# A change to a kernel

A Trainium2 kernel in raw Bass. Each change is traced through the code before it is run; then its result is given, and at the end why.

## The inputs

From the reference program:

~~~python
kernel_name = 'mk_rec_standalone_d1_rec_r8_a6f00c'
_drawn_inputs = setup_inputs
def setup_inputs(seed: int=0):
    np.random.seed(seed)
    _w = jnp.asarray
    def _rec_inputs():
        import jax
        import jax.numpy as jnp
        _rk = jax.random.key(seed)
        r_sequence_ids = jax.random.randint(jax.random.fold_in(_rk, 1), (1024, 200), 35, 109962, jnp.int32)
        return r_sequence_ids
    r_sequence_ids = _rec_inputs()
    def _L0_rec_setup():
        import jax, jax.numpy as jnp
        import numpy as np
        N_ITEMS = 12500
        HIDDEN = 512
        BATCH = 64
        SEQ = 200
        key = jax.random.key(seed)
        k1, k2, k3 = jax.random.split(key, 3)
        sequence_ids = jax.random.randint(k1, (BATCH, SEQ), 0, 13750, dtype=jnp.int64 if jax.config.jax_enable_x64 else jnp.int32)
        emb_table = jax.random.normal(k2, (N_ITEMS, HIDDEN), dtype=jnp.float32) * 0.02
        proj_w = jax.random.normal(k3, (HIDDEN, N_ITEMS), dtype=jnp.float32) * 0.02
        proj_b = jnp.zeros((N_ITEMS,), dtype=jnp.float32)
        return {'sequence_ids': sequence_ids, 'emb_table': emb_table, 'proj_w': proj_w, 'proj_b': proj_b}
    _L0_rec_all = _L0_rec_setup()
    _L0_rec_in = {k: v for k, v in _L0_rec_all.items() if k in ('emb_table', 'proj_w', 'proj_b')}
    del _L0_rec_all
    return {'r_sequence_ids': r_sequence_ids, 'L0_rec_emb_table': _L0_rec_in['emb_table'], 'L0_rec_proj_w': _L0_rec_in['proj_w'], 'L0_rec_proj_b': _L0_rec_in['proj_b']}
def setup_inputs(seed=0):
    import zlib
    import numpy as np
    out = dict(_drawn_inputs(seed))
    spreads = {'L0_rec_proj_b': (0.0, 0.1)}
    factors = {'L0_rec_emb_table': 2.918, 'L0_rec_proj_w': 2.914}
    for name, (base, spread) in spreads.items():
        noise = np.random.default_rng([zlib.crc32(name.encode()), seed]).standard_normal(out[name].shape)
        drawn = base * np.exp(spread * noise) if base else spread * noise
        out[name] = jnp.asarray(drawn.astype(out[name].dtype))
    for name, factor in factors.items():
        out[name] = (out[name] * factor).astype(out[name].dtype)
    return out
~~~

## The kernel

This version passes the check below. Lines that stand in the diff are not repeated here, as marked.

~~~python
import concourse.bass as bass
# ... lines 2 to 8 stand in the diff
    P = 128
    USERS, SEQ = ids.shape
    ITEMS, HID = table.shape
    TILES = USERS // P
    K = HID // P
    TOP = 8
    BW = 500
    NB = ITEMS // BW
    BACK = 2
    TURNS = TOP // BACK
    ROUNDS = 5
    SORTED = ROUNDS * TOP
# ... lines 21 to 40 stand in the diff
    for q in range(LOADS):
        for t in range(1, TILES):
            if JOIN[t] == q:
                steps += [(x, t, 1) for x in range(start[t], q)]
        here = [t for t in range(TILES) if JOIN[t] <= q < start[t] + NB]
        steps.append((q, here[0], len(here)))
    units = [(q, first + m) for q, first, n in steps for m in range(n)]
    UNITS = len(units)
    assert UNITS == TILES * NB
    first_unit = [min(r for r, (x, _) in enumerate(units) if x == q) for q in range(LOADS)]
    last_unit = [max(r for r, (x, _) in enumerate(units) if x == q) for q in range(LOADS)]
    joined = [min(r for r, (_, x) in enumerate(units) if x == t) for t in range(TILES)]
    stores, at = [], 0
    for q, first, n in steps:
        for m in range(0, n, GROUP):
            stores.append((at + m, q, first + m, min(GROUP, n - m)))
# ... lines 57 to 63 stand in the diff
    out_view = out.rearrange("(m p) n -> p m n", p=P)
    ids_view = ids.rearrange("(m p) s -> p m s", p=P)
    bias_view = bias.rearrange("(b n) -> b n", n=BW)
    ctx = ExitStack()
    with ctx:
        def sb(name, shape, dt):
            return ctx.enter_context(nc.sbuf_tensor(name, shape, dt))
        def sem(name):
            return ctx.enter_context(nc.semaphore(name))
# ... lines 73 to 80 stand in the diff
        limit = sb("limit", [P, MORE], I32)
        over = sb("over", [P, TILES, MORE], F32)
        ones = sb("ones", [P, 1], F32)
        zero = sb("zero", [P, 1], F32)
        hit = sb("hit", [1, TILES, MORE], F32)
        rounds_f = sb("rounds_f", [1, 2 * TILES], F32)
        need = sb("need", [1, 2 * TILES], I32)
        many = sb("many", [P, 2 * TILES], BF16)
        fits = sb("fits", [P, TILES], F32)
        misses = sb("misses", [P, TILES], F32)
        rest = sb("rest", [P, TILES], BF16)
        before = sb("before", [P, TILES], F32)
        through = sb("through", [P, TILES], F32)
        ones_b = sb("ones_b", [P, P], BF16)
        earlier = sb("earlier", [P, P], BF16)
        slot_row = sb("slot_row", [P, P], I32)
# ... lines 97 to 109 stand in the diff
        mean = sb("mean", [P, HID], F32)
        ident = sb("ident", [P, P], F32)
        mean_hi = sb("mean_hi", [P, TILES, K * P], F32R)
        mean_lo = sb("mean_lo", [P, TILES, K * P], F32R)
        fb_key = sb("fb_key", [P, SEQ + AGAIN], F32)
        fb_top = sb("fb_top", [P, TOP], F32)
        fb_index = sb("fb_index", [P, TOP], U32)
        fb_rows = sb("fb_rows", [P, BACK, HID], F32)
        w_raw = sb("w_raw", [P, RAW, K, BW], F32)
        w_hi = sb("w_hi", [P, SPLIT, K, BW], F32R)
        w_lo = sb("w_lo", [P, SPLIT, K, BW], F32R)
        bias_sb = sb("bias_sb", [P, BIAS, BW], F32)
        stage = sb("stage", [P, STAGE, GROUP, BW], F32)
        valid = stage[:].rearrange("p g m n -> p (g m n)")[:, 0:TILES * SEQ].rearrange("p (t s) -> p t s", t=TILES)
        acc = ctx.enter_context(nc.psum_tensor("acc", [P, BANKS, 512], F32))
        turned = ctx.enter_context(nc.psum_tensor("turned", [P, K * P], F32))
        sums = ctx.enter_context(nc.psum_tensor("sums", [P, HID], F32))
        overs = sums[0:1]
        s_ids0 = sem("first_ids_loaded")
        s_ids = sem("ids_loaded")
        s_const = sem("constants_set")
        s_ident = sem("identity_built")
        s_sort = sem("sort_steps")
        s_index = sem("index_ready")
        s_totals = sem("totals_summed")
        s_before = sem("places_summed")
        s_select = sem("select_steps")
        s_listed = sem("rests_listed")
        s_placed = sem("places_ready")
        s_slot = sem("slot_steps")
        s_rest_index = sem("rest_index_ready")
        s_rest_zeroed = sem("rest_rows_zeroed")
        s_rest_rows = sem("rest_rows_gathered")
        s_rest = sem("rests_summed")
        s_rest_mean = sem("rest_means_ready")
        s_count = sem("count_steps")
        s_overs = sem("overs_summed")
# ... lines 147 to 153 stand in the diff
        s_mean_lo = sem("mean_lo_ready")
        s_fb = [sem(f"branch_steps{t}") for t in range(TILES)]
        s_fb_go = sem("branch_index_ready")
        s_fb_rows = sem("branch_rows_gathered")
        s_pool_passed = sem("pool_passed")
        s_dve_passed = sem("dve_passed")
        s_raw = [sem(f"w_loaded{i}") for i in range(RAW)]
        s_bias = [sem(f"bias_loaded{i}") for i in range(BIAS)]
        s_w_hi = sem("w_hi_ready")
        s_w_lo = sem("w_lo_ready")
        s_product = sem("products_done")
        s_moved = sem("banks_freed")
        s_stored = [sem(f"stored{i}") for i in range(STAGE)]
        block = ctx.enter_context(nc.Block())
        def further(engine, t):
            return (engine.value_load(need[0:1, t + TILES:t + TILES + 1], min_val=0, max_val=MORE),
                    engine.value_load(need[0:1, t:t + 1], min_val=0, max_val=MORE * TILES))
        @block.sync
        def _(sp):
            def load_w(q):
                if q >= RAW:
                    sp.wait_ge(s_w_lo, q - RAW + 1)
                sp.dma_start(w_raw[:, q % RAW], w_view[:, :, bass.ts(q % NB, BW)]).then_inc(s_raw[q % RAW], 16)
            def load_bias(q):
                if q >= BIAS:
                    sp.wait_ge(s_moved, last_unit[q - BIAS] + 1)
                sp.dma_start(bias_sb[:, q % BIAS],
                             bias_view[q % NB:q % NB + 1].to_broadcast([P, BW])).then_inc(s_bias[q % BIAS], 16)
            def store(g):
                r, q, first, n = stores[g]
                sp.wait_ge(s_moved, r + n)
                sp.dma_start(out_view[:, first:first + n, bass.ts(q % NB, BW)],
                             stage[:, g % STAGE, 0:n]).then_inc(s_stored[g % STAGE], 16)
            sp.dma_start(ids_sb[:, 0], ids_view[:, 0]).then_inc(s_ids0, 16)
            sp.dma_start(ids_sb[:, 1:], ids_view[:, 1:]).then_inc(s_ids, 16)
            for q in range(RAW):
                load_w(q)
            for q in range(BIAS):
                load_bias(q)
            for q in range(RAW, SPLIT + RAW):
                load_w(q)
            for r in range(UNITS):
                for g in range(len(stores)):
                    if stores[g][0] + stores[g][3] - 1 == r:
                        store(g)
                for q in range(SPLIT + RAW, LOADS):
                    if split_due[q - RAW] == r:
                        load_w(q)
                for q in range(BIAS, LOADS):
                    if last_unit[q - BIAS] == r:
                        load_bias(q)
            for i in range(STAGE):
                sp.wait_ge(s_stored[i], 16 * len(range(i, len(stores), STAGE)))
        @block.gpsimd
        def _(pool):
            def alone():
                pool.sem_inc(s_pool_passed, 1)
            pool.memset(ident[:], 0.0).then_inc(s_ident, 1)
            pool.wait_ge(s_ident, 1)
            pool.affine_select(out=ident[:], in_=ident[:], compare_op=ALU.not_equal, fill=1.0, base=0,
                               pattern=[[-1, P]], channel_multiplier=1).then_inc(s_ident, 1)
            pool.iota(limit[:], pattern=[[TOP, MORE]], base=FAST, channel_multiplier=0).then_inc(s_ident, 1)
            pool.iota(slot_row[:], pattern=[[1, P]], base=0, channel_multiplier=0).then_inc(s_ident, 1)
            pool.iota(slot_col[:], pattern=[[1, 1]], base=0, channel_multiplier=1).then_inc(s_ident, 1)
            pool.memset(ones_b[:], 1.0).then_inc(s_ident, 1)
            pool.wait_ge(s_ident, 6)
            pool.affine_select(out=earlier[:], in_=ones_b[:], compare_op=ALU.is_ge, fill=0.0, base=-1,
                               pattern=[[1, P]], channel_multiplier=-1).then_inc(s_ident, 1)
            def gather(dst, column):
                return pool.indirect_dma_start(
                    out=dst, out_offset=None, in_=table,
                    in_offset=bass.IndirectOffsetOnAxis(ap=column, axis=0),
                    bounds_check=ITEMS - 1, oob_is_err=False)
            for t in range(TILES):
                for j in range(FAST):
                    c = FAST * t + j
                    if j == REST_AT:
# ... lines 231 to 237 stand in the diff
                        pool.wait_ge(s_zeroed, c // CH + 1)
# ... lines 239 to 245 stand in the diff
                    with pool.Fori(0, rounds) as r:
                        for turn in range(TURNS):
                            pool.wait_ge(s_fb_go, TURNS * (rounds_before + r) + (turn + 1))
                            alone()
                            for c in range(BACK):
                                gather(fb_rows[:, c], fb_index[:, BACK * turn + c:BACK * turn + c + 1]).then_inc(
                                    s_fb_rows, 16)
        @block.scalar
        def _(act):
# ... lines 255 to 261 stand in the diff
                if q >= SPLIT:
                    act.wait_ge(s_product, last_unit[q - SPLIT] + 1)
                act.wait_ge(s_raw[q % RAW], 16 * (q // RAW + 1))
                nc.scalar.activation(w_hi[:, q % SPLIT], w_raw[:, q % RAW], ACT.Copy).then_inc(s_w_hi, 1)
            def mean_high(t):
                act.wait_ge(s_turned, t + 1)
                nc.scalar.activation(mean_hi[:, t], turned[:], ACT.Copy).then_inc(s_mean_hi, 1)
            def clear_rest(t):
                if t:
                    act.wait_ge(s_rest, t)
# ... lines 272 to 280 stand in the diff
            ring = ROWS // CH
            for g in range(ring):
                clear(g)
            clear_rest(0)
            w_high(0)
            w_high(1)
# ... lines 287 to 315 stand in the diff
                dve.sem_inc(s_dve_passed, 1)
            def keys(dst, t, step, at):
                dve.tensor_scalar(shift[:], ids_sb[:, t], 0.0, float(ITEMS), ALU.is_lt, ALU.mult).then_inc(step, 1)
                dve.wait_ge(step, at + 1)
                dve.tensor_tensor(dst, shift[:], ids_sb[:, t], ALU.add).then_inc(step, 1)
                dve.wait_ge(step, at + 2)
                dve.tensor_scalar(dst, dst, 0.0, -1.0, ALU.max, ALU.mult).then_inc(step, 1)
                dve.wait_ge(step, at + 3)
                dve.tensor_scalar(dst, dst, float(ITEMS), 0.0, ALU.add, ALU.max).then_inc(step, 1)
                dve.wait_ge(step, at + 4)
            def sort(t, r):
# ... lines 327 to 336 stand in the diff
            def add_further(t):
                rounds, rounds_before = further(dve, t)
                with dve.If(rounds > 0):
                    keys(fb_key[:, 0:SEQ], t, s_fb[t], 0)
                    at = KEY_OPS
                    for r in range(LISTED // TOP):
                        dve.max(fb_top[:], fb_key[:, 0:SEQ]).then_inc(s_fb[t], 1)
                        dve.wait_ge(s_fb[t], at + 2 * r + 1)
                        dve.match_replace(fb_key[:, 0:SEQ], fb_top[:], fb_key[:, 0:SEQ], -1.0).then_inc(s_fb[t], 1)
                        dve.wait_ge(s_fb[t], at + 2 * r + 2)
                    at += 2 * (LISTED // TOP) + 1
                    dve.tensor_copy(fb_key[:, SEQ:], fb_top[:, TOP - AGAIN:]).then_inc(s_fb[t], 1)
                    dve.wait_ge(s_fb[t], at)
                    per_round = 2 * TURNS + 2
                    with dve.Fori(0, rounds) as r:
                        step = per_round * r + at
                        dve.max(fb_top[:], fb_key[:]).then_inc(s_fb[t], 1)
                        dve.wait_ge(s_fb[t], step + 1)
                        alone()
                        dve.match_replace(fb_key[:], fb_top[:], fb_key[:], -1.0).then_inc(s_fb[t], 1)
                        dve.tensor_scalar(fb_index[:], fb_top[:], -1.0, float(ITEMS), ALU.mult, ALU.add)
                        for turn in range(TURNS):
                            dve.memset(fb_rows[:], 0.0).then_inc(s_fb_go, 1)
                            done = TURNS * (rounds_before + r) + (turn + 1)
                            dve.wait_ge(s_fb_rows, 16 * BACK * done)
                            for c in range(BACK):
                                dve.tensor_tensor(sums[:], sums[:], fb_rows[:, c], ALU.add).then_inc(s_fb[t], 1)
                                dve.wait_ge(s_fb[t], step + (2 + BACK * turn + c + 1))
                            alone()
            def add_column(c):
# ... lines 367 to 384 stand in the diff
                dve.tensor_scalar(rank[:], turned[:, PLACE:PLACE + 1], -1.0, own_slot[:], ALU.mult, ALU.add).then_inc(s_slot, 1)
                dve.wait_ge(s_slot, 3 * t + 1)
                dve.scalar_tensor_tensor(chosen[:], slots[:, 0:REST], rank[:], turned[:, VALUES:VALUES + REST],
                                         ALU.is_equal, ALU.mult).then_inc(s_slot, 1)
# ... lines 389 to 398 stand in the diff
                dve.wait_ge(s_rest_mean, t + 1)
                dve.scalar_tensor_tensor(mean[:], sums[:], inv_count[:, t:t + 1], rest_mean[:], ALU.mult,
                                         ALU.add).then_inc(s_mean, 1)
            def mean_low(t):
                dve.wait_ge(s_mean_hi, t + 1)
                dve.tensor_tensor(mean_lo[:, t], turned[:], mean_hi[:, t].bitcast(F32), ALU.subtract).then_inc(
# ... lines 405 to 412 stand in the diff
                if r == first_unit[q]:
                    dve.wait_ge(s_bias[q % BIAS], 16 * (q // BIAS + 1))
                if r == stores[g][0] and g >= STAGE:
                    dve.wait_ge(s_stored[g % STAGE], 16 * (g // STAGE))
                dve.wait_ge(s_product, r + 1)
                dve.tensor_tensor(stage[:, g % STAGE, r - stores[g][0]], acc[:, r % BANKS, 0:BW],
                                  bias_sb[:, q % BIAS], ALU.add).then_inc(s_moved, 1)
            dve.memset(zero[:], 0.0).then_inc(s_const, 1)
            dve.memset(ones[:], 1.0).then_inc(s_const, 1)
            dve.wait_ge(s_ids0, 16)
            for r in range(ROUNDS):
                sort(0, r)
            dve.wait_ge(s_ids, 16)
            dve.tensor_scalar(valid, ids_sb[:], float(ITEMS), None, ALU.is_lt).then_inc(s_count, 1)
            dve.wait_ge(s_count, 1)
            dve.tensor_reduce(count[:], valid, AX.X, ALU.add).then_inc(s_count, 1)
            dve.wait_ge(s_count, 2)
            dve.tensor_scalar(many[:, 0:TILES], count[:], -float(FAST), 0.0, ALU.add, ALU.max).then_inc(s_count, 1)
            dve.tensor_scalar(many[:, TILES:], count[:], float(SORTED), None, ALU.is_gt).then_inc(s_count, 1)
            dve.tensor_scalar(count1[:], count[:], 1.0, None, ALU.max).then_inc(s_count, 1)
            dve.wait_ge(s_ident, 7)
            dve.tensor_tensor(over[:], count[:].rearrange("p (t o) -> p t o", o=1).to_broadcast([P, TILES, MORE]),
                              limit[:].rearrange("p (o r) -> p o r", o=1).to_broadcast([P, TILES, MORE]),
                              ALU.is_gt).then_inc(s_count, 1)
            dve.tensor_copy(slots[:], slot_row[:])
            dve.tensor_copy(own_slot[:], slot_col[:])
            dve.wait_ge(s_count, 5)
            dve.reciprocal(inv_count[:], count1[:]).then_inc(s_count, 1)
            dve.wait_ge(s_totals, 1)
            dve.tensor_scalar(misses[:], turned[:, TOTALS + TILES:TOTALS + 2 * TILES], 0.5, None, ALU.is_lt).then_inc(s_count, 1)
            dve.wait_ge(s_count, 8)
            dve.scalar_tensor_tensor(fits[:], turned[:, TOTALS:TOTALS + TILES], P + 0.5, misses[:], ALU.is_lt,
                                     ALU.mult).then_inc(s_count, 1)
            dve.wait_ge(s_count, 9)
            dve.tensor_tensor(rest[:], many[:, 0:TILES], fits[:], ALU.mult).then_inc(s_count, 1)
            dve.tensor_scalar(misses[:], fits[:], -1.0, 1.0, ALU.mult, ALU.add).then_inc(s_count, 1)
            dve.wait_ge(s_overs, 1)
            dve.tensor_scalar(hit[:].rearrange("o t r -> o (t r)"), overs[0:1, 0:TILES * MORE], 1.0, None,
                              ALU.min).then_inc(s_count, 1)
            dve.wait_ge(s_before, 1)
            dve.tensor_copy(before[:], turned[:, BEFORE:BEFORE + TILES]).then_inc(s_count, 1)
            dve.wait_ge(s_count, 13)
            dve.tensor_tensor(through[:], before[:], rest[:], ALU.add).then_inc(s_count, 1)
            dve.wait_ge(s_count, 14)
            choose(0)
# ... lines 458 to 499 stand in the diff
                    mean_low(joined.index(r + TURN_AHEAD + 1))
        @block.tensor
        def _(pe):
            def turn(t):
                pe.wait_ge(s_mean, t + 1)
                if t:
                    pe.wait_ge(s_mean_lo, t)
                for k in range(K):
                    last = nc.tensor.transpose(turned[:, k * P:(k + 1) * P], mean[:, k * P:(k + 1) * P], ident[:])
# ... lines 509 to 530 stand in the diff
            nc.tensor.matmul(turned[:, TOTALS:TOTALS + 2 * TILES], ones_b[:], many[:], start=True, stop=True).then_inc(s_totals, 1)
            nc.tensor.matmul(overs[0:1, 0:TILES * MORE], ones[:], over[:].rearrange("p t r -> p (t r)"),
                             start=True, stop=True).then_inc(s_overs, 1)
            pe.wait_ge(s_count, 10)
# ... lines 535 to 550 stand in the diff
                    pe.wait_ge(s_mean_lo, t + 1)
                if r == first_unit[q]:
                    pe.wait_ge(s_w_lo, q + 1)
                if r >= BANKS:
                    pe.wait_ge(s_moved, r - BANKS + 1)
                bank = acc[:, r % BANKS, 0:BW]
                for k in range(K):
                    hi, lo = (x[:, t, k * P:(k + 1) * P] for x in (mean_hi, mean_lo))
                    high, low = (x[:, q % SPLIT, k] for x in (w_hi, w_lo))
                    nc.tensor.matmul(bank, hi, high, start=k == 0, stop=False)
                    nc.tensor.matmul(bank, hi, low, start=False, stop=False)
                    last = nc.tensor.matmul(bank, lo, high, start=False, stop=k == K - 1)
                last.then_inc(s_product, 1)
_INS = ["r_sequence_ids", "L0_rec_emb_table", "L0_rec_proj_w", "L0_rec_proj_b"]
def kernel(**inputs):
    import numpy as _np
    import concourse.bacc as _bacc
    from concourse import mybir as _mybir
    from concourse.bass_utils import run_bass_kernel_spmd as _run
    nc = _bacc.Bacc("TRN2", target_bir_lowering=False, num_devices=1)
    arrays, args = {}, []
    for name in _INS:
        a = _np.ascontiguousarray(inputs[name])
        arrays[f"in_{name}_dram"] = a
        args.append(nc.dram_tensor(f"in_{name}_dram", a.shape, _mybir.dt.from_np(a.dtype), kind="ExternalInput").ap())
    shape = (arrays["in_r_sequence_ids_dram"].shape[0], arrays["in_L0_rec_proj_w_dram"].shape[1])
    args.append(nc.dram_tensor("out_0_dram", shape, _mybir.dt.float32, kind="ExternalOutput").ap())
    mean_embedding_projection(nc, *args)
    r = _run(nc, [arrays], core_ids=[0])
    return r.results[0]["out_0_dram"]
~~~

## The check

Each version is built for the chip and then run in the instruction-level simulator with its race detector on. The run must end, and the outputs must be finite and agree with the reference within bounds. A version can fail by a data race, a semaphore race, a deadlock, NaN or inf, wrong values, a read of memory that it has not written, or a refusal by the build. The simulator fills memory that was never written with NaN and refuses most reads of bytes that still belong to an earlier tile. The race detector takes semaphore waits and drains, with what follows from them, as order. Queue order serves between TensorE's matmuls and transposes, except in the row-tile case below; on another engine it does not order a compute instruction's write after an earlier compute instruction's read, whatever the distance. It also counts as data races, when nothing orders them, two engines on one PSUM bank and 32-partition quadrant, reads included; two matmuls from different row tiles of one tiling mode into one bank and quadrant; and two Pool instructions in which different Q7 cores both read or both write the same 16 partitions, the cores being counted from each operand's start partition. A wait on an engine's compute instruction covers its earlier compute instructions. Most reads of SBUF or PSUM bytes last written under another tensor's name are refused, padding included.

## Change 1, to the kernel above

~~~diff
--- before.py
+++ after.py
@@ -2,7 +2,7 @@
 from concourse import mybir
 from contextlib import ExitStack
 def mean_embedding_projection(nc, ids, table, proj, bias, out, FAST=26,
-                              JOIN=(0, 11, 16, 20, 23, 25, 27, 29)):
+                              JOIN=(0, 8, 12, 15, 18, 20, 22, 24)):
     F32, F32R, BF16 = mybir.dt.float32, mybir.dt.float32r, mybir.dt.bfloat16
     I32, U32 = mybir.dt.int32, mybir.dt.uint32
     ALU, ACT, AX = mybir.AluOpType, mybir.ActivationFunctionType, mybir.AxisListType
@@ -21,20 +21,21 @@
     REST = SORTED - FAST
     REST_AT = 18
     LISTED = -(-FAST // TOP) * TOP
-    RAW, SPLIT, BIAS, ROWS, LISTS, BANKS = 2, 5, 4, 12, 2, 6
+    RAW, SPLIT, BIAS, ROWS, PLACED, BANKS = 2, 5, 4, 12, 2, 6
     CH = 2
+    ON_PE = 2
     COLS = FAST * TILES
     GROUP, STAGE = 2, 6
     AGAIN = LISTED - FAST
     MORE = -(-(SEQ - FAST) // TOP)
     KEY_OPS = 4
     SORT_OPS = KEY_OPS + 2 * ROUNDS
-    SORT_NEXT, SELECT_NEXT, LIST_NEXT, SLOTS_NEXT = (1, 3, 5, 7, 9), 11, 16, 21
-    SPLIT_FIRST = (0, 2, 4, 7, 10)
-    TURN_AHEAD, MEAN_AHEAD, REST_AHEAD, SUM_AHEAD = 2, 4, 5, 6
+    SORT_FIRST, SORT_AHEAD = 4, 2
+    SORT_NEXT, SELECT_NEXT = (3, 7, 11, 15, 19), 23
+    TURN_AHEAD, MEAN_AHEAD, REST_AHEAD, SUM_AHEAD = 1, 3, 3, 3
     VALUES, PLACE, TOTALS, BEFORE = P, P + REST, 2 * P, 2 * P + 2 * TILES
     assert NB * BW == ITEMS and FAST % CH == 0 and ROWS % CH == 0 and STAGE * GROUP * BW >= TILES * SEQ
-    assert len(SORT_NEXT) == ROUNDS and len(SPLIT_FIRST) == SPLIT and PLACE < TOTALS
+    assert len(SORT_NEXT) == ROUNDS and PLACE < TOTALS and SORT_FIRST == ON_PE + SORT_AHEAD
     start = [max(0, q - (SPLIT - 1)) if t else 0 for t, q in enumerate(JOIN)]
     LOADS = start[-1] + NB
     steps = []
@@ -57,7 +58,7 @@
         at += n
     def column_due(c):
         t, j = divmod(c, FAST)
-        begin, end = max(0, joined[t - 1] - MEAN_AHEAD + 1), joined[t] - SUM_AHEAD
+        begin, end = (joined[t - 1] - MEAN_AHEAD + 1, joined[t] - SUM_AHEAD) if t >= ON_PE else (2, joined[t] - 2)
         return begin + (end - begin) * j // (FAST - 1)
     split_due = [None] * SPLIT + [min(last_unit[q - SPLIT] + 1, first_unit[q] - 1) for q in range(SPLIT, LOADS)]
     w_view = proj.rearrange("(k p) n -> p k n", p=P)
@@ -73,8 +74,8 @@
         ids_sb = sb("ids_sb", [P, TILES, SEQ], I32)
         shift = sb("shift", [P, SEQ], F32)
         key = sb("key", [P, SEQ], F32)
-        top = sb("top", [P, SORTED], F32)
-        index = sb("index", [P, LISTS, SORTED], U32)
+        top = sb("top", [P, TILES, SORTED], F32)
+        index = sb("index", [P, TILES, SORTED], U32)
         count = sb("count", [P, TILES], F32)
         count1 = sb("count1", [P, TILES], F32)
         inv_count = sb("inv_count", [P, TILES], F32)
@@ -97,13 +98,12 @@
         slot_col = sb("slot_col", [P, 1], I32)
         slots = sb("slots", [P, P], F32)
         own_slot = sb("own_slot", [P, 1], F32)
-        below = sb("below", [P, P], F32)
         select = sb("select", [P, P], F32)
-        placed = sb("placed", [P, LISTS, P], F32)
+        placed = sb("placed", [P, PLACED, P], F32)
         rank = sb("rank", [P, 1], F32)
         chosen = sb("chosen", [P, REST], F32)
         value = sb("value", [P, 1], F32)
-        rest_index = sb("rest_index", [P, LISTS], U32)
+        rest_index = sb("rest_index", [P, TILES], U32)
         rest_rows = sb("rest_rows", [P, HID], F32)
         rest_mean = sb("rest_mean", [P, HID], F32)
         rows = sb("rows", [P, ROWS, HID], F32)
@@ -147,7 +147,9 @@
         s_need = sem("needs_ready")
         s_zeroed = sem("groups_zeroed")
         s_rows = [sem(f"rows_gathered{i}") for i in range(ROWS)]
+        s_added = sem("columns_added_by_tensor")
         s_summed = sem("columns_summed")
+        s_cleared = sem("sums_cleared")
         s_mean = sem("means_ready")
         s_turned = sem("means_turned")
         s_mean_hi = sem("mean_hi_ready")
@@ -231,7 +233,7 @@
                         pool.wait_ge(s_rest_index, t + 1)
                         pool.wait_ge(s_rest_zeroed, t + 1)
                         alone()
-                        gather(rest_rows[:], rest_index[:, t % LISTS:t % LISTS + 1]).then_inc(s_rest_rows, 16)
+                        gather(rest_rows[:], rest_index[:, t:t + 1]).then_inc(s_rest_rows, 16)
                     if j % TOP == 0:
                         pool.wait_ge(s_index, ROUNDS * t + j // TOP + 1)
                     if c % CH == 0:
@@ -239,7 +241,7 @@
                         alone()
                     elif j % TOP == 0:
                         alone()
-                    gather(rows[:, c % ROWS], index[:, t % LISTS, j:j + 1]).then_inc(s_rows[c % ROWS], 16)
+                    gather(rows[:, c % ROWS], index[:, t, j:j + 1]).then_inc(s_rows[c % ROWS], 16)
                 pool.wait_ge(s_need, 1)
                 rounds, rounds_before = further(pool, t)
                 with pool.If(rounds > 0):
@@ -255,7 +257,11 @@
             def clear(g):
                 c = CH * g
                 if c >= ROWS:
-                    act.wait_ge(s_summed, c - ROWS + CH)
+                    used = c - ROWS + CH
+                    if used <= FAST * ON_PE:
+                        act.wait_ge(s_added, used)
+                    else:
+                        act.wait_ge(s_summed, used - FAST * ON_PE)
                 nc.scalar.activation(rows[:, c % ROWS:c % ROWS + CH].rearrange("p c d -> p (c d)"),
                                      zero[:, 0:1].to_broadcast([P, CH * HID]), ACT.Copy).then_inc(s_zeroed, 1)
             def w_high(q):
@@ -272,9 +278,12 @@
                 nc.scalar.activation(rest_rows[:], zero[:, 0:1].to_broadcast([P, HID]), ACT.Copy).then_inc(s_rest_zeroed, 1)
             def place(t):
                 act.wait_ge(s_rest_index, t + 1)
-                nc.scalar.activation(placed[:, t % LISTS], turned[:, 0:P], ACT.Copy).then_inc(s_placed, 1)
+                nc.scalar.activation(placed[:, t % PLACED], turned[:, 0:P], ACT.Copy).then_inc(s_placed, 1)
             def rest_share(t):
-                act.wait_ge(s_rest, t + 1)
+                if t < ON_PE:
+                    act.wait_ge(s_added, FAST * (t + 1))
+                else:
+                    act.wait_ge(s_rest, t + 1)
                 nc.scalar.activation(rest_mean[:], turned[:], ACT.Copy,
                                      scale=inv_count[:, t:t + 1]).then_inc(s_rest_mean, 1)
             act.wait_ge(s_const, 1)
@@ -287,29 +296,31 @@
             place(0)
             for g in range(FAST // CH):
                 clear(g + ring)
-                if 1 <= g < SPLIT - 1:
-                    w_high(1 + g)
-            place(1)
+                if g % 2 and 2 + g // 2 < SPLIT:
+                    w_high(2 + g // 2)
             rest_share(0)
             clear_rest(1)
             mean_high(0)
             for r in range(UNITS):
+                if r - 1 in joined[:-1]:
+                    place(joined.index(r - 1) + 1)
                 for q in range(SPLIT, LOADS):
                     if split_due[q] == r + 1:
                         w_high(q)
-                for t in range(1, TILES - 1):
-                    if column_due(FAST * t + SLOTS_NEXT) + 1 == r:
-                        place(t + 1)
-                if r + REST_AHEAD + 1 in joined[1:]:
-                    t = joined.index(r + REST_AHEAD + 1)
-                    rest_share(t)
-                    if t + 1 < TILES:
-                        clear_rest(t + 1)
+                if r + REST_AHEAD in joined[1:]:
+                    t = joined.index(r + REST_AHEAD)
+                    if t >= ON_PE:
+                        rest_share(t)
+                        if t + 1 < TILES:
+                            clear_rest(t + 1)
                 for g in range(FAST // CH, COLS // CH - ring):
                     if column_due(CH * g + CH - 1) == r:
                         clear(g + ring)
-                if r + TURN_AHEAD + 1 in joined[1:]:
-                    mean_high(joined.index(r + TURN_AHEAD + 1))
+                if r == joined[1] - 2:
+                    rest_share(1)
+                    clear_rest(2)
+                if r + TURN_AHEAD in joined[1:]:
+                    mean_high(joined.index(r + TURN_AHEAD))
         @block.vector
         def _(dve):
             def alone():
@@ -327,10 +338,10 @@
                 at = SORT_OPS * t
                 if r == 0:
                     keys(key[:], t, s_sort, at)
-                eight = top[:, TOP * r:TOP * (r + 1)]
+                eight = top[:, t, TOP * r:TOP * (r + 1)]
                 dve.max(eight, key[:]).then_inc(s_sort, 1)
                 dve.wait_ge(s_sort, at + KEY_OPS + 2 * r + 1)
-                dve.tensor_scalar(index[:, t % LISTS, TOP * r:TOP * (r + 1)], eight, -1.0, float(ITEMS),
+                dve.tensor_scalar(index[:, t, TOP * r:TOP * (r + 1)], eight, -1.0, float(ITEMS),
                                   ALU.mult, ALU.add).then_inc(s_index, 1)
                 dve.match_replace(key[:], eight, key[:], -1.0).then_inc(s_sort, 1)
                 dve.wait_ge(s_sort, at + KEY_OPS + 2 * r + 2)
@@ -367,18 +378,17 @@
                 t, j = divmod(c, FAST)
                 dve.wait_ge(s_rows[c % ROWS], 16 * (c // ROWS + 1))
                 if j == 0:
-                    if t:
-                        dve.wait_ge(s_mean, t)
+                    dve.wait_ge(s_mean, t)
                     dve.tensor_copy(sums[:], rows[:, c % ROWS]).then_inc(s_summed, 1)
                 else:
-                    dve.wait_ge(s_summed, c)
+                    dve.wait_ge(s_summed, c - FAST * ON_PE)
                     dve.tensor_tensor(sums[:], sums[:], rows[:, c % ROWS], ALU.add).then_inc(s_summed, 1)
             def choose(t):
                 if t:
                     dve.wait_ge(s_listed, t)
-                dve.tensor_scalar(below[:], slots[:], through[:, t:t + 1], None, ALU.is_lt).then_inc(s_select, 1)
+                dve.tensor_scalar(select[:], slots[:], through[:, t:t + 1], None, ALU.is_lt).then_inc(s_select, 1)
                 dve.wait_ge(s_select, 2 * t + 1)
-                dve.scalar_tensor_tensor(select[:], slots[:], before[:, t:t + 1], below[:], ALU.is_ge,
+                dve.scalar_tensor_tensor(select[:], slots[:], before[:, t:t + 1], select[:], ALU.is_ge,
                                          ALU.mult).then_inc(s_select, 1)
             def fill_slots(t):
                 dve.wait_ge(s_listed, t + 1)
@@ -389,10 +399,16 @@
                 dve.wait_ge(s_slot, 3 * t + 2)
                 dve.tensor_reduce(value[:], chosen[:], AX.X, ALU.add).then_inc(s_slot, 1)
                 dve.wait_ge(s_slot, 3 * t + 3)
-                dve.tensor_scalar(rest_index[:, t % LISTS:t % LISTS + 1], value[:], -1.0, float(ITEMS),
+                dve.tensor_scalar(rest_index[:, t:t + 1], value[:], -1.0, float(ITEMS),
                                   ALU.mult, ALU.add).then_inc(s_rest_index, 1)
             def mean_of(t):
-                dve.wait_ge(s_summed, FAST * (t + 1))
+                if t >= ON_PE:
+                    dve.wait_ge(s_summed, FAST * (t + 1 - ON_PE))
+                else:
+                    if t:
+                        dve.wait_ge(s_mean, t)
+                    dve.memset(sums[:], 0.0).then_inc(s_cleared, 1)
+                    dve.wait_ge(s_cleared, t + 1)
                 add_further(t)
                 if t:
                     dve.wait_ge(s_turned, t)
@@ -405,8 +421,11 @@
                     s_mean_lo, 1)
             def w_low(q):
                 dve.wait_ge(s_w_hi, q + 1)
-                dve.tensor_tensor(w_lo[:, q % SPLIT], w_raw[:, q % RAW], w_hi[:, q % SPLIT].bitcast(F32),
-                                  ALU.subtract).then_inc(s_w_lo, 1)
+                half = K // 2
+                dve.tensor_tensor(w_lo[:, q % SPLIT, 0:half], w_raw[:, q % RAW, 0:half],
+                                  w_hi[:, q % SPLIT, 0:half].bitcast(F32), ALU.subtract)
+                dve.tensor_tensor(w_lo[:, q % SPLIT, half:], w_raw[:, q % RAW, half:],
+                                  w_hi[:, q % SPLIT, half:].bitcast(F32), ALU.subtract).then_inc(s_w_lo, 1)
             def move_out(r):
                 q, _ = units[r]
                 g = max(x for x in range(len(stores)) if stores[x][0] <= r)
@@ -458,42 +477,45 @@
             dve.tensor_tensor(hit[:], hit[:], misses[0:1].rearrange("o (t r) -> o t r", r=1).to_broadcast([1, TILES, MORE]),
                               ALU.mult).then_inc(s_count, 1)
             fill_slots(0)
-            for c in range(FAST):
-                add_column(c)
-                if c in SPLIT_FIRST:
-                    w_low(SPLIT_FIRST.index(c))
-                if c == 1:
-                    dve.wait_ge(s_count, 15)
-                    dve.memset(rounds_f[:, 0:1], 0.0)
-                    for t in range(1, TILES):
-                        dve.tensor_reduce(rounds_f[:, t:t + 1], hit[:, 0:t].rearrange("o t r -> o (t r)"), AX.X, ALU.add)
-                    dve.tensor_reduce(rounds_f[:, TILES:], hit[:], AX.X, ALU.add).then_inc(s_count, 1)
-                    dve.wait_ge(s_count, 16)
-                    dve.tensor_copy(need[:], rounds_f[:]).then_inc(s_need, 1)
-                    dve.wait_ge(s_need, 1)
-                if c - 8 in SORT_NEXT:
-                    sort(1, SORT_NEXT.index(c - 8))
-                if c == SLOTS_NEXT:
-                    choose(1)
-            fill_slots(1)
+            w_low(0)
+            dve.wait_ge(s_count, 15)
+            dve.memset(rounds_f[:, 0:1], 0.0)
+            for t in range(1, TILES):
+                dve.tensor_reduce(rounds_f[:, t:t + 1], hit[:, 0:t].rearrange("o t r -> o (t r)"), AX.X, ALU.add)
+            dve.tensor_reduce(rounds_f[:, TILES:], hit[:], AX.X, ALU.add).then_inc(s_count, 1)
+            dve.wait_ge(s_count, 16)
+            dve.tensor_copy(need[:], rounds_f[:]).then_inc(s_need, 1)
+            dve.wait_ge(s_need, 1)
+            w_low(1)
+            for r in range(ROUNDS):
+                sort(1, r)
+            w_low(2)
+            choose(1)
+            for r in range(ROUNDS):
+                sort(2, r)
+            w_low(3)
+            for r in range(ROUNDS):
+                sort(3, r)
+            w_low(4)
             mean_of(0)
             mean_low(0)
             for r in range(UNITS):
                 move_out(r)
+                if r in joined[:-1]:
+                    fill_slots(joined.index(r) + 1)
                 for q in range(SPLIT, LOADS):
                     if split_due[q] == r:
                         w_low(q)
-                for c in range(FAST, COLS):
+                for c in range(FAST * ON_PE, COLS):
                     if column_due(c) == r:
                         add_column(c)
                         t, j = divmod(c, FAST)
-                        if t + 1 < TILES:
-                            if j in SORT_NEXT:
-                                sort(t + 1, SORT_NEXT.index(j))
-                            if j == SELECT_NEXT:
-                                choose(t + 1)
-                            if j == SLOTS_NEXT:
-                                fill_slots(t + 1)
+                        if t + SORT_AHEAD < TILES and j in SORT_NEXT:
+                            sort(t + SORT_AHEAD, SORT_NEXT.index(j))
+                        if t + 1 < TILES and j == SELECT_NEXT:
+                            choose(t + 1)
+                if r == joined[0] + 1:
+                    choose(2)
                 if r + MEAN_AHEAD in joined[1:]:
                     mean_of(joined.index(r + MEAN_AHEAD))
                 if r + TURN_AHEAD + 1 in joined[1:]:
@@ -509,22 +531,24 @@
                 last.then_inc(s_turned, 1)
             def list_rest(t):
                 pe.wait_ge(s_select, 2 * t + 2)
-                if t == 1:
-                    pe.wait_ge(s_placed, t)
-                    pe.wait_ge(s_rest_index, t)
-                if t > 1:
-                    pe.wait_ge(s_mean_lo, t - 1)
+                if t:
+                    pe.wait_ge(s_mean_lo, t)
                 nc.tensor.transpose(turned[:, 0:P], select[:], ident[:])
-                nc.tensor.matmul(turned[:, VALUES:VALUES + REST], select[:], top[:, FAST:SORTED], start=True, stop=True)
+                nc.tensor.matmul(turned[:, VALUES:VALUES + REST], select[:], top[:, t, FAST:SORTED], start=True, stop=True)
                 nc.tensor.matmul(turned[:, PLACE:PLACE + 1], select[:], before[:, t:t + 1],
                                  start=True, stop=True).then_inc(s_listed, 1)
-            def sum_rest(t):
+            def sum_rest(t, start, stop):
+                pe.wait_ge(s_placed, t + 1)
                 pe.wait_ge(s_rest_rows, 16 * (t + 1))
-                pe.wait_ge(s_placed, min(t + 2, TILES))
-                pe.wait_ge(s_rest_index, min(t + 2, TILES))
-                if t + 1 == TILES:
-                    pe.wait_ge(s_mean_lo, t)
-                nc.tensor.matmul(turned[:], placed[:, t % LISTS], rest_rows[:], start=True, stop=True).then_inc(s_rest, 1)
+                nc.tensor.matmul(turned[:], placed[:, t % PLACED], rest_rows[:], start=start, stop=stop).then_inc(s_rest, 1)
+            def sum_column(c):
+                t, j = divmod(c, FAST)
+                if j == 0:
+                    pe.wait_ge(s_placed, t + 1)
+                if j == FAST - 1:
+                    sum_rest(t, False, False)
+                pe.wait_ge(s_rows[c % ROWS], 16 * (c // ROWS + 1))
+                nc.tensor.matmul(turned[:], ident[:], rows[:, c % ROWS], start=j == 0, stop=j == FAST - 1).then_inc(s_added, 1)
             pe.wait_ge(s_count, 6)
             pe.wait_ge(s_const, 2)
             pe.wait_ge(s_ident, 7)
@@ -535,16 +559,18 @@
             nc.tensor.matmul(turned[:, BEFORE:BEFORE + TILES], earlier[:], rest[:], start=True, stop=True).then_inc(s_before, 1)
             pe.wait_ge(s_count, 14)
             list_rest(0)
-            list_rest(1)
-            sum_rest(0)
+            for c in range(FAST):
+                sum_column(c)
             turn(0)
             for r in range(UNITS):
                 q, t = units[r]
-                for x in range(1, TILES - 1):
-                    if column_due(FAST * x + LIST_NEXT) + 1 == r:
-                        list_rest(x + 1)
-                if r + REST_AHEAD in joined[1:]:
-                    sum_rest(joined.index(r + REST_AHEAD))
+                if r - 1 in joined[:-1]:
+                    list_rest(joined.index(r - 1) + 1)
+                for c in range(FAST, FAST * ON_PE):
+                    if column_due(c) == r:
+                        sum_column(c)
+                if r + REST_AHEAD in joined[ON_PE:]:
+                    sum_rest(joined.index(r + REST_AHEAD), True, True)
                 if r + TURN_AHEAD in joined[1:]:
                     turn(joined.index(r + TURN_AHEAD))
                 if r == joined[t]:
~~~

### Trace

1. The hunks, in order.
- `JOIN` becomes (0, 8, 12, 15, 18, 20, 22, 24).
- `LISTS` becomes `PLACED`. `ON_PE = 2`, `SORT_FIRST` and `SORT_AHEAD` are new, and the AHEAD constants become 1, 3, 3, 3.
- `column_due` gets a second range for tiles below `ON_PE`.
- `top`, `index` and `rest_index` are kept per tile. `below` goes. `s_added` and `s_cleared` are new.
- Pool: the gathers index by `t`.
- Scalar: `clear` waits `s_added` or `s_summed`. `rest_share` waits `s_added` for t < 2. The loop order changes, with `rest_share(1)` and `clear_rest(2)` at `r == joined[1] - 2`.
- Vector: column counts are offset by 52, `choose` works in place, `mean_of` clears `sums` for t < 2, `w_low` is split in halves, and the prologue and loop are re-placed.
- Tensor: `sum_column` accumulates tiles 0 and 1 in `turned`, `sum_rest` takes start/stop, and `list_rest` moves to one unit after each join.

2. Schedule numbers. NB = 12500/500 = 25, TILES = 8, SPLIT = 5. `start` = 0, 4, 8, 11, 14, 16, 18, 20, and LOADS = 45. Loads 0 to 7 give tile 0 units 0 to 7. At q = 8 the catch-up (x = 4..7, tile 1) takes units 8 to 11, so `joined[1]` = 8. At q = 12 the catch-up starts at unit 20, so `joined[2]` = 20. The rest are 33, 49, 63, 79, 97. The per-load unit counts sum to 200 = TILES * NB, so that assert holds. SORT_FIRST = 4 = 2 + 2 and PLACE = 142 < 256 hold too.

3. Do the catch-ups still find their weights and bias? Unit 8 reads w slot 4 (x = 4). `split_due[9]` = min(8 + 1, 14 - 1) = 9, after that use. The bias of q = 8 reuses slot 0 and waits `last_unit[4] + 1` = 9 moves, and its first use is unit 12. A later case: `split_due[25]` = min(97 + 1, 108) = 98. These orders hold.

4. Is the split `w_low` covered? Only the second half increments `s_w_lo`. A wait on an engine's compute instruction covers its earlier compute instructions, so both halves are landed for the tensor engine and for the reload of `w_raw`. Closed.

5. Tile 0 on the tensor engine. `sum_column(0)` waits `s_placed` ≥ 1; `place(0)` waits `s_rest_index` ≥ 1, which follows the vector reads of `turned`. Start is at j = 0, the rest matmul uses start False before j = 25, and stop is at j = 25. No other write enters that bank in between, so the PSUM rule in the Trainium skill, that a start clears the flags of the bank over the written quadrants, causes no loss. The operands `ident` and `rows` are F32 in SBUF, output in PSUM: legal.

6. Does the prologue run? The scalar engine clears groups 0 to 5, then `clear(6)` to `clear(18)` wait `s_added` 2 to 26. Gathers 0 to 25 need groups 0 to 12; group 12 waits `s_added` ≥ 14. `w_high(2..4)` stand at g = 1, 3, 5 and need `s_added` 4, 8, 12. `load_w(4)` needs `s_w_lo` ≥ 3, and `w_low(2)` comes after `w_high(2)`. `rest_share(0)` needs `s_added` ≥ 26. No cycle. `mean_of(0)` clears `sums` after `s_count` 13 covered the `overs` read.

7. `choose` in place: the second instruction waits `s_select` 2t + 1, and the first waits `s_listed` ≥ t, so the tensor reads of `select` are finished. Closed.

8. Tile 1 columns: `column_due` = 2 + 4j // 25, so r = 2 holds j 0..6, r = 3 holds 7..12, r = 4 holds 13..18, r = 5 holds 19..24 and r = 6 holds j = 25 (column 51). `list_rest(1)` at tensor r = 1 has `s_mean_lo` ≥ 1; vector `fill_slots(1)` at r = 0 waits `s_listed` ≥ 2, which does not need later vector work. Column 38 at r = 3 needs group 19, cleared at scalar r = 2 after `s_added` ≥ 28. Column 44 at r = 4 needs group 22, cleared at scalar r = 3. Columns up to 51 arrive.

9. Can the scalar engine get through r = 6? The clears come in `for g in range(FAST // CH, COLS // CH - ring)` with `column_due(CH * g + CH - 1) == r`.
- g = 25: column 51 is due at 6. `clear(31)` has used = 62 - 12 + 2 = 52, so it waits `s_added` ≥ 52. The tensor engine delivers this.
- g = 26: column 53 is tile 2, j = 1. begin = 8 - 3 + 1 = 6 and end = 20 - 3 = 17, so the due unit is 6 + 11 // 25 = 6. `clear(32)` has c = 64 and used = 54, which exceeds `FAST * ON_PE` = 52, so it runs `act.wait_ge(s_summed, 2)`.
Only after this loop stands `if r == joined[1] - 2: rest_share(1)`, that is, at r = 6 as well.

10. Who raises `s_summed` to 2? Only `add_column` on the vector engine, for columns 52 and 53, both due at vector r = 6. Vector r = 5 meets `r + MEAN_AHEAD in joined[1:]` (5 + 3 = 8) and calls `mean_of(1)`, which contains `dve.wait_ge(s_rest_mean, t + 1)`, a wait for 2. `s_rest_mean` rises only in `rest_share`; tile 0 gave 1, tile 1 gives the second.

11. Could another path break this? The general `rest_share` branch (`r + REST_AHEAD in joined[1:]`) fires for t = 1 at r = 5 but is skipped by `if t >= ON_PE`. `column_due(52)` is 6 too, so no add precedes `mean_of(1)`. The scalar queue is strict FIFO by the Trainium skill's page on the tensor engine's queue depths, and each wait blocks what follows. Hence scalar `clear(32)` waits for vector `add_column(53)`, vector `mean_of(1)` waits for scalar `rest_share(1)`, and that one stands behind `clear(32)`.

12. Later tiles, briefly: for t ≥ 2 `rest_share` stands before the clears of its unit, so this ordering arises at tile 1 only. The tensor engine stalls at `turn(1)`, whose `s_mean` ≥ 2 never comes, so the other queues drain into waits.

13. Weighing: the prologue and tile 1 accumulation show no unordered access, and the buffers read there are written first. The cycle at r = 6 does not depend on timing or data. The forecast is a hang between the scalar and vector engines, met before any unit of tile 1.

Verdict before the run: it deadlocks (chance of passing: 3 in 100).

### Result

The version deadlocked.

~~~text
DeadlockException: Deadlock detected!
simulate(): machine quiescent with 11 timeline(s) still parked — deadlock:
  Core 0: ACT waits for DVE, DVE waits for ACT.
  The program has branches, so an instruction said to be still to come may never run.
  Core 0: ACT is stuck at I-2099 (Activation, kernel.py:265): columns_summed (Sem134) is 0 and must be >= 2. DVE I-2927 (TensorCopy, kernel.py:382) would add 1, but comes 4 instructions after I-2920, where DVE is stuck; 155 more instructions would add to it.
  Core 0: DVE is stuck at I-2920 (TensorScalarPtr, kernel.py:416): rest_means_ready (Sem116) is 1 and must be >= 2. ACT I-2101 (Activation, kernel.py:287) would add 1, but comes 1 instruction after I-2099, where ACT is stuck; 6 more instructions would add to it.
  Core 0: PL is stuck at I-928 (EventSemaphore, just before kernel.py:225): groups_zeroed (Sem120) is 32 and must be >= 33. ACT I-2099 (Activation, kernel.py:265) would add 1, but ACT is stuck at it; 71 more instructions would add
~~~

## Trying a fix

Steps 9 to 11 found it: `columns_summed` 0 of 2 is scalar `clear(32)`, and `rest_means_ready` 1 of 2 is vector `mean_of(1)`. The same slip recurs: scalar `mean_high` follows clears at `joined[t] - 1`, while vector `mean_low` waits at `joined[t] - 2`. Both need reordering.

~~~diff
--- before.py
+++ after.py
@@ -314,12 +314,12 @@
                         if t + 1 < TILES:
                             clear_rest(t + 1)
+                if r == joined[1] - 2:
+                    rest_share(1)
+                    clear_rest(2)
                 for g in range(FAST // CH, COLS // CH - ring):
                     if column_due(CH * g + CH - 1) == r:
                         clear(g + ring)
-                if r == joined[1] - 2:
-                    rest_share(1)
-                    clear_rest(2)
-                if r + TURN_AHEAD in joined[1:]:
-                    mean_high(joined.index(r + TURN_AHEAD))
+                if r + TURN_AHEAD + 1 in joined[1:]:
+                    mean_high(joined.index(r + TURN_AHEAD + 1))
         @block.vector
         def _(dve):
~~~

Column 51 uses group 25, cleared at scalar r = 4, so `rest_share(1)` needs no clear of r = 6. `clear(32)` then meets columns 52 and 53 before `mean_low(1)`. `clear(33)` waits for column 55 at r = 7, now behind `mean_high(1)`. Later tiles have the same order. Buffers and counts stay. The remaining risk is a race or wrong value that the deadlock hid. Chance of passing: 82 in 100.

The patched version passed the check.

The run confirms the patched version as a whole; it was not run on a chip. The patch cures the fault by order alone: counts and clear conditions stay. The move of `mean_high` was not tried alone, so its need rests on the code. It gives up the change's place for `mean_high`: the scalar work of unit `joined[t] - 1` now queues behind a wait for `turn(t)`. The printed code shows no further place to mend.

## Why change 1 failed

The rule is that of step 11: in a strict FIFO queue, a wait must not stand ahead of work that its own release needs. It follows from the strict FIFO order that the Trainium skill's page on the tensor engine gives for the scalar and vector queues, so a chip would hang too.

Before the change, `rest_share` stood ahead of the clears of its unit. `mean_high` and `mean_low` shared the condition `r + TURN_AHEAD + 1`, so the columns that those clears awaited came before `mean_low`.

The trace in hindsight. The forecast was right. Steps 9 to 11 decided it, and they hold. The recount confirms joins at 8, 20, 33, 49, 63, 79 and 97, and used = 54.

Step 12 is incomplete: it looked only at `rest_share` and missed the order of `mean_high` and `mean_low`. That pattern recurs for tile 2, where a clear of scalar r = 19 waits for column 81 ahead of `mean_high(2)`. Vector adds column 81 at r = 19, after `mean_low(2)` at r = 18 has waited for `mean_high(2)`.

The patched version has neither cycle. Its pass also settles the doubts of steps 3 to 8 as far as the simulator goes, since it keeps those lines.

To carry over. When a ring's release moves from one engine's counter to another's partway through a loop, trace the first clear on the new counter. Check which result the releasing engine needs before it can count, and whether that result is queued behind the clear; then repeat the check for every handoff whose two sides moved by different numbers of units, here `mean_high` and `mean_low`.
